# A change to a kernel

A Trainium2 kernel in raw Bass for eight cores. Each change is traced through the code before it is run; then its result is given, and at the end why.

## The inputs

From the reference program:

~~~python
kernel_name = 'mk_decoder_preln_d1_seqx_r8_2d7449'
~~~

The reference program's inputs, by name, type and shape, before any split over the cores:

~~~text
x: float32 [2, 256, 512]
ctx_4096: float32 [2, 512, 512]
L0_attn_norm_w: float32 [512]
L0_attn_in_proj_w: float32 [18560, 512]
L0_attn_conv_w: float32 [10240, 4]
L0_attn_conv_b: float32 [10240]
L0_attn_dt_bias: float32 [128]
L0_attn_A_log: float32 [128]
L0_attn_Dp: float32 [128]
L0_attn_gnorm_w: float32 [8192]
L0_attn_out_proj_w: float32 [512, 8192]
L0_xattn_x1_scale: float32 [1]
L0_xattn_x1_zp: float32 [1]
L0_xattn_x2_scale: float32 [1]
L0_xattn_x2_zp: float32 [1]
L0_ffn_W_up: float32 [512, 512]
L0_ffn_gate_w: float32 [4, 512]
L0_ffn_expert_bias: float32 [4]
L0_ffn_lora_A: float32 [4, 8, 512]
L0_ffn_lora_B: float32 [4, 512, 8]
~~~

## The kernel

This version passes the check below. Parts that the changes do not touch are left out, as marked.

~~~python
from contextlib import ExitStack
import numpy as np
import concourse.bass as bass
from concourse import mybir
P = 128
D_MODEL = 512
HALF = D_MODEL // 2
KT = D_MODEL // P
SEQS, SEQ = 2, 256
CORES = 8
OWN = SEQS * SEQ // CORES
WIN = SEQ
HIST = WIN - OWN
GROUPS = 8
LAST = GROUPS - 1
WARM_UP = 44
FIRST_WARM_UP = 56
GCH = 1024
PAIRS = GCH // P
BLOCK = GCH // 2
HB = 8
HD = 64
DUO = 4 * HD
DUOS = PAIRS // 2
# ... lines 25 to 28 left out
QRAW = 5
TAPS = 4
CONVS = 2 + PAIRS
EPS = 1e-5
EXPERTS, RANK = 4, 8
LORA = EXPERTS * RANK
NZ = LORA + EXPERTS
ROUND = float(2 ** 23)
MID = 128.0
# ... lines 38 to 43 left out
def past(eng, s, count):
    if count > 0:
        eng.wait_ge(s, count)
class Steps:
    def __init__(self, sem, names):
        self.sem, self.names, self.made = sem, list(names), 0
    def did(self, ins, name):
        assert self.names[self.made] == name, (self.names[self.made], name)
        self.made += 1
        ins.then_inc(self.sem, 1)
    def until(self, name):
        return self.sem, self.names.index(name) + 1
def decoder_program(nc, x_win, live_in, w_hid, w_bc, w_gate, w_dt, conv_tab, d_tab, gn_tab, nw_tab, dtb_tab,
                    alog_tab, w_out, ctx_in, w_up, w_z, lora_b, consts, acs_rows, out):
    with ExitStack() as stack:
        def sem(name):
            return stack.enter_context(nc.semaphore(name))
        top = [(nc.sbuf_base + 63) // 64 * 64]
        def put(name, shape, dt=F32, at=top):
            size = int(np.prod(shape[1:])) * (2 if dt == BF16 else 4)
            t = nc.alloc_sbuf_tensor_at(name, shape, dt, offset=at[0])
            at[0] += (size + 31) // 32 * 32
            return t
        ident = put("ident", [P, P])
        ident_bf = put("ident_bf", [P, P], BF16)
        pair = put("pair", [P, P])
# ... lines 70 to 79 left out
        gn_all = put("gn_all", [P, GROUPS, PAIRS])
        d_all = put("d_all", [P, GROUPS, HB])
        cst = put("cst", [P, 8])
# ... lines 83 to 97 left out
        eacs_col = put("eacs_col", [P, GROUPS, HB])
# ... lines 99 to 114 left out
        acc = put("acc", [OWN, D_MODEL], at=early)
        n_t = put("n_t", [OWN, D_MODEL], at=early)
        col = put("col", [OWN, D_MODEL], at=early)
        nrm = put("nrm", [OWN, D_MODEL], at=early)
        assert early[0] <= top[0]
        bc_raw = put("bc_raw", [P, 2, 2, D_MODEL])
        hid_raw = put("hid_raw", [P, HRAW, 4, D_MODEL])
        gate_raw = put("gate_raw", [P, QRAW, GCH])
        wo_raw = put("wo_raw", [P, QRAW, 2, D_MODEL])
        w_hi = put("w_hi", [P, WRING, D_MODEL], F32R)
        w_lo = put("w_lo", [P, WRING, D_MODEL], F32R)
# ... lines 126 to 131 left out
        hcf = put("hcf", [P, 2, DUOS, 2, 4 * HD])
        rows = put("rows", [P, 2, HB, OWN])
        dec = put("dec", [P, HB, OWN])
        mix = put("mix", [P, HB, OWN])
        skip = put("skip", [P, HB, OWN])
        thg = put("thg", [P, BLOCK])
        gate = put("gate", [P, BLOCK])
        y_old = put("y_old", [P, BLOCK])
        y_sum = put("y_sum", [P, BLOCK])
# ... lines 141 to 147 stand in the diff
        lvl2 = put("lvl2", [P, KT, D_MODEL], BF16)
# ... lines 149 to 166 stand in the diff
        hit = put("hit", [OWN, EXPERTS])
        turn = put("turn", [OWN, EXPERTS])
        zm = put("zm", [OWN, LORA])
        zm_t = put("zm_t", [LORA, OWN])
        res = put("res", [P, HALF])
# ... lines 172 to 174 left out
        ps_p = [bank("ps_p0"), bank("ps_p1")]
        ps_t = [bank("ps_t0"), bank("ps_t1")]
        ps_g, ps_s, ps_d, ps_o = bank("ps_g"), bank("ps_s"), bank("ps_d"), bank("ps_o")
# ... lines 178 to 191 left out
        stored = sem("stored")
        pool_pre = Steps(sem("pool_pre"), (
# ... lines 194 to 196 left out
        vec_pre = Steps(sem("vec_pre"), (
# ... lines 198 to 202 left out
        act_pre = Steps(sem("act_pre"), (
            "warm", "hf0", "hf1", "hhi0", "hhi1", "conv_half", "exp_a", "abs", "ex", "fex", "acs_twice", "eacs_twice"))
        pe_pre = Steps(sem("pe_pre"), ("turn_h0", "turn_h1", "dt", "tables"))
# ... lines 206 to 213 left out
        hcf_made = sem("hcf_made")
# ... lines 215 to 223 left out
        yold_made = sem("yold_made")
        ydiag_made = sem("ydiag_made")
        yold_scaled = sem("yold_scaled")
        ysum_made = sem("ysum_made")
        yg_made = sem("yg_made")
        gate_projected = sem("gate_projected")
        gate_tanh = sem("gate_tanh")
        gate_made = sem("gate_made")
        ssq_made = sem("ssq_made")
        ss_summed = sem("ss_summed")
        ss_kept = sem("ss_kept")
        rstd_made = sem("rstd_made")
        y_turned = sem("y_turned")
# ... lines 237 to 243 stand in the diff
        lvl2_made = sem("lvl2_made")
        pe_tail = Steps(sem("pe_tail"), ("col", "joined", "lvl1_turned", "row", "x", "n_turned", "z", "zm_turned",
                                         "ffn"))
# ... lines 247 to 254 stand in the diff
            return SLOTS * g + 1 + d
        def slots(body, start=0):
            for g in range(start, GROUPS + 2):
                for i in range(SLOTS):
                    body(g, i, SLOTS * g + i)
        def tiles_of(k):
            g, i = divmod(k, SLOTS)
            if not has(g):
# ... lines 263 to 270 left out
        def turn_bank(g, at):
            return ps_t[at % 2]
        DUO3, BC, DUO0, DUO1, YT, DUO2 = range(6)
        block = stack.enter_context(nc.Block())
        @block.sync
        def _(sp):
            def load_bc(g):
                past(sp, proj_made, slot(g - 2, -1) + 1)
                sp.dma_start(bc_raw[:, g % 2], w_bc[g]).then_inc(bc_in[g % 2], 16)
            def load_hid(g, half):
# ... lines 281 to 283 left out
                sp.dma_start(hid_raw[:, m % HRAW], w_hid[m]).then_inc(hid_in[m % HRAW], 16)
            def load_gate(g):
                first = 0 if g == 0 else KT * g + QRAW - KT
                for n in range(first, min(KT * (g + 1) + QRAW - KT, KT * GROUPS)):
                    past(sp, gate_projected, n - QRAW + 1)
                    sp.dma_start(gate_raw[:, n % QRAW], w_gate[n]).then_inc(gate_in[n % QRAW], 16)
            def load_wo(g):
                first = 0 if g == 0 else 4 * g + QRAW - 4
                for n in range(first, min(4 * (g + 1) + QRAW - 4, 4 * GROUPS)):
                    past(sp, out_made, n - QRAW + 1)
                    sp.dma_start(wo_raw[:, n % QRAW], w_out[n]).then_inc(wo_in[n % QRAW], 16)
            def load_rows(g):
                past(sp, diff_made, g - 1)
                for b in range(2):
                    src = acs_rows[2 * g + b:2 * g + b + 1].to_broadcast([OWN, HB, OWN])
                    sp.dma_start(rows[b * OWN:(b + 1) * OWN, g % 2], src).then_inc(rows_in[g % 2], 16)
            for b in range(2):
                sp.dma_start(xt[:, b], x_win[b * P:(b + 1) * P]).then_inc(x_in[b], 16)
            load_bc(0)
            sp.dma_start(wdt[:], w_dt).then_inc(wdt_in, 16)
# ... lines 304 to 310 left out
            sp.wait_ge(*vec_pre.until("acs_own"))
            sp.dma_start(acs_rows.rearrange("b h t -> (b h) t"), acs_h[:, HIST:WIN]).then_inc(rows_out, 16)
            sp.wait_ge(rows_out, 16)
            load_rows(0)
            load_rows(1)
            for g in range(1, GROUPS + 1):
                if has(g):
                    load_gate(g)
                if has(g + 1):
# ... lines 320 to 322 left out
                if has(g + 1):
                    load_bc(g + 1)
                    load_hid(g + 1, 1)
                    load_rows(g + 1)
                if g == 1:
                    sp.wait_ge(*pool_pre.until("residual"))
                    sp.dma_start(ctx_raw[:], ctx_in).then_inc(ctx_loaded, 16)
                if g == 4:
# ... lines 331 to 338 stand in the diff
            pool_pre.did(nc.gpsimd.memset(half_f[:], -0.5), "half")
            for ap, name in ((ident, "zero_ident"), (ident_bf, "zero_ident_bf"), (pair, "zero_pair")):
                pool_pre.did(nc.gpsimd.memset(ap[:], 0.0), name)
            pool_pre.did(nc.gpsimd.memset(upper[:], 1.0), "ones_upper")
            pool_pre.did(nc.gpsimd.memset(one_row[:], 1.0), "one_row")
# ... lines 344 to 347 left out
            for ap, name in ((ident, "ident"), (ident_bf, "ident_bf")):
                pool_pre.did(nc.gpsimd.affine_select(out=ap[:], in_=ap[:], compare_op=ALU.not_equal, fill=1.0, base=0,
                                                     pattern=[[-1, P]], channel_multiplier=1), name)
            for n, base in enumerate((0, OWN, -OWN)):
                pool_pre.did(nc.gpsimd.affine_select(out=pair[:], in_=pair[:], compare_op=ALU.not_equal, fill=1.0,
                                                     base=base, pattern=[[-1, P]], channel_multiplier=1), f"pair{n}")
                pool.wait_ge(*pool_pre.until(f"pair{n}"))
# ... lines 355 to 357 left out
            for b in range(2):
                own = slice(b * OWN, (b + 1) * OWN)
# ... lines 360 to 390 left out
            def skip_mixed(g):
                pool.wait_ge(dt_mixed, g + 1)
                pool.wait_ge(skip_made, g + 1)
                nc.gpsimd.tensor_tensor(mix[:], mix[:], skip[:], ALU.add).then_inc(mix_made, 1)
# ... lines 395 to 423 left out
            for n in range(2):
                pool.wait_ge(*vec_tail.until(f"var{n}"))
# ... lines 426 to 428 left out
        def _(act):
            act.dma_start(nw[:], nw_tab).then_inc(nw_in, 16)
            act.dma_start(live[:], live_in.to_broadcast([P, WIN])).then_inc(dt_tabs_in, 16)
# ... lines 432 to 447 left out
            for k in range(2):
                act_pre.did(nc.scalar.activation(h_f[:, k, :], ps_t[0][:, k * WIN:(k + 1) * WIN], ACT.Copy,
                                                 scale=nw[:, k:k + 1]), f"hf{k}")
# ... lines 451 to 461 left out
            def tap(g, i, k):
# ... lines 463 to 469 left out
                for c, at, to, n in parts:
                    ins = nc.scalar.activation(cacc[:, k % 2, to:to + n], src[:, at:at + n], ACT.Identity,
                                               bias=conv_all[:, g, c, TAPS:TAPS + 1],
                                               scale=conv_all[:, g, c, TAPS - 1:TAPS])
                ins.then_inc(tapped, 1)
            def tanh_conv(i, k):
                act.wait_ge(conved, 6 * (k + 1))
                n = WIN + OWN if i == 0 else 2 * WIN
                nc.scalar.activation(ps_p[k % 2][:, 0:n], cacc[:, k % 2, 0:n], ACT.Tanh).then_inc(conv_tanh, 1)
            def keep_cb_old(g):
                act.wait_ge(cb_made, g + 1)
                past(act, yold_made, g)
                nc.scalar.copy(cb_old[:].rearrange("j t i -> j (t i)"), ps_t[BC % 2][:, 0:2 * OWN]
                               ).then_inc(cb_old_made, 1)
            def decay(g):
                act.wait_ge(diff_made, g + 1)
                nc.scalar.activation(dec[:], dec[:], ACT.Relu, scale=-1.0).then_inc(fall_made, 1)
                act.wait_ge(fall_made, g + 1)
                nc.scalar.activation(dec[:], dec[:], ACT.Exp, scale=-1.0).then_inc(decay_made, 1)
            def tanh_gate(g):
                act.wait_ge(gate_projected, KT * (g + 1))
# ... lines 491 to 499 stand in the diff
                    act.wait_ge(ctx_loaded, 16)
                nc.scalar.activation(ctx_raw[:, k], ctx_raw[:, k], ACT.Relu, scale=inv[:, 1:2], bias=cst[:, 3:4]
                                     ).then_inc(ctx_scaled, 1)
            def context_levels(k):
                act.wait_ge(ctx_rounded, k + 1)
                nc.scalar.activation(lvl2[:, k], ctx_raw[:, k], ACT.Identity, bias=unround[:, 0:1]
                                     ).then_inc(lvl2_made, 1)
            def step_sizes():
                act.wait_ge(*pe_pre.until("dt"))
                act_pre.did(nc.scalar.activation(dt_abs[:], ps_o[:, 0:WIN], ACT.Abs, bias=dtb[:, 0:1]), "abs")
                act.wait_ge(*act_pre.until("abs"))
                act_pre.did(nc.scalar.activation(ex[:], dt_abs[:], ACT.Exp, scale=-1.0), "ex")
            def factors():
                act.wait_ge(*vec_pre.until("acs_own"))
                act_pre.did(nc.scalar.activation(fex[:], acs_h[:, 0:HIST], ACT.Exp, scale=-1.0,
                                                 bias=acs_h[:, HIST - 1:HIST]), "fex")
                own = acs_h[:, HIST:WIN].unsqueeze(1).to_broadcast([P, 2, OWN])
                act_pre.did(nc.scalar.activation(colsrc[:, 0], own, ACT.Copy), "acs_twice")
                act_pre.did(nc.scalar.activation(colsrc[:, 2], own, ACT.Exp), "eacs_twice")
            def step(g, i, k):
# ... lines 520 to 524 left out
                if k == 0:
                    for dst, src in ((gn_all, gn_tab), (cst, consts.to_broadcast([P, 8]))):
                        act.dma_start(dst[:], src).then_inc(late_tabs_in, 16)
                    for b in range(2):
                        act.dma_start(d_all[b * OWN:(b + 1) * OWN], d_tab[b:b + 1].to_broadcast([OWN, GROUPS, HB])
# ... lines 530 to 532 left out
                if i == 2 and has(g):
# ... lines 534 to 536 left out
                if i == 3 and has(g - 1):
# ... lines 538 to 540 left out
                if has(g):
                    tanh_conv(i, k)
                if i == (4 if g == LAST else 3) and has(g):
                    tanh_gate(g)
                if i == 3 and has(g) and g:
                    decay(g)
                if k == SLOTS:
                    decay(0)
                if k == 2:
                    factors()
# ... lines 551 to 564 stand in the diff
                nc.tensor.matmul(dst, hi, h_hi[:, k, :], start=first, stop=False)
                nc.tensor.matmul(dst, lo, h_hi[:, k, :], start=False, stop=False)
                return nc.tensor.matmul(dst, hi, h_lo[:, k, :], start=False, stop=last)
            def keep_warm(bank, n):
                for _ in range(n):
                    nc.tensor.matmul(bank[:, 0:P], ident_bf[:], ident_bf[:], start=True, stop=True)
            pe.wait_ge(*pool_pre.until("ident_bf"))
            keep_warm(ps_g, FIRST_WARM_UP)
            pe.wait_ge(*pool_pre.until("ident"))
            for b in range(2):
                pe.wait_ge(*vec_pre.until(f"hs{b}"))
                for k in range(KT):
                    at = (k % 2) * WIN + b * P
                    ins = nc.tensor.transpose(ps_t[k // 2][:, at:at + P], hs[:, b, k * P:(k + 1) * P], ident[:])
# ... lines 579 to 632 left out
            def turn_duo(g, d, at):
                k = slot(g, d)
                pe.wait_ge(silu_made, k + 1)
                if at == DUO3:
                    past(pe, yt_kept, g)
                    past(pe, hcf_made, DUOS * g + 1)
                elif at == DUO0:
                    past(pe, hcf_made, DUOS * g)
# ... lines 641 to 643 left out
                else:
                    pe.wait_ge(hcf_made, DUOS * g + 2)
                for c in range(2):
                    for t in range(2):
                        ins = nc.tensor.transpose(ps_t[at % 2][:, (2 * c + t) * P:(2 * c + t + 1) * P],
                                                  hid[:, k % 2, t, c * P:(c + 1) * P], ident[:])
                ins.then_inc(turned, 1)
# ... lines 651 to 657 stand in the diff
                    for b, part in enumerate(rows):
                        dst = ps_s[b * OWN:(b + 1) * OWN, at].rearrange("i (d c) -> i d c", c=DUO)
# ... lines 660 to 670 stand in the diff
                        own = slice(b * OWN, (b + 1) * OWN)
# ... lines 672 to 679 stand in the diff
                    n = KT * g + k
                    pe.wait_ge(gate_in[n % QRAW], 16 * (n // QRAW + 1))
                    for b in range(2):
                        ins = nc.tensor.matmul(ps_g[b * OWN:(b + 1) * OWN, :], h_f[:, k, HIST:WIN],
                                               gate_raw[:, n % QRAW, b * BLOCK:(b + 1) * BLOCK],
                                               start=(k == 0), stop=(k == KT - 1))
                    ins.then_inc(gate_projected, 1)
            def turn_y(g):
                pe.wait_ge(yg_made, g + 1)
                pe.wait_ge(hcf_made, DUOS * (g + 1) + (1 if has(g + 1) else 0))
# ... lines 690 to 704 stand in the diff
                                               wo_raw[:, n % QRAW, b, :], start=(s == 0), stop=(s == 3))
                    ins.then_inc(out_made, 1)
            def column_sums():
                pe.wait_ge(lvl2_made, KT)
                past(pe, silu_made, SLOTS * GROUPS)
                for k in range(KT):
                    ins = nc.tensor.matmul(ps_p[1][0:OWN, :], ones_bf[:], lvl2[:, k, :], start=(k == 0),
                                           stop=(k == KT - 1))
                pe_tail.did(ins, "col")
            def step(g, i, k):
                c = g - 1
                if k == 0:
                    project_steps()
                if has(g):
                    project(g, i, k)
                if i == 0:
# ... lines 721 to 742 stand in the diff
                        turn_duo(g, 0, DUO0)
                if i == 3:
                    if has(g):
                        project_gate(g)
                    if g == 0:
                        turn_duo(g, 0, DUO0)
# ... lines 749 to 765 stand in the diff
            keep_warm(ps_p[0], WARM_UP // 2)
            pe.wait_ge(out_added, GROUPS)
# ... lines 768 to 777 stand in the diff
                ins = nc.tensor.matmul(ps_t[1][0:OWN, 0:1], lvl1_t[:, k, :], ones_bf[:, 0:1], start=(k == 0),
                                       stop=(k == KT - 1))
            pe_tail.did(ins, "row")
            for k in range(KT):
                ins = nc.tensor.matmul(ps_g[0:OWN, :], lvl1_t[:, k, :], lvl2[:, k, :], start=(k == 0),
                                       stop=(k == KT - 1))
            pe_tail.did(ins, "x")
            keep_warm(ps_s, WARM_UP // 4)
            halves = [(slice(b * OWN, (b + 1) * OWN), slice(b * HALF, (b + 1) * HALF)) for b in range(2)]
            pe.wait_ge(*vec_tail.until("acc"))
            for to, c in halves:
                nc.tensor.matmul(ps_s[to, 0:HALF], ident[0:OWN, 0:OWN], acc[:, c], start=True, stop=False)
            keep_warm(ps_p[0], WARM_UP // 4)
            pe.wait_ge(*vec_tail.until("nrm"))
            for k in range(KT):
                ins = nc.tensor.transpose(ps_t[0][:, k * OWN:(k + 1) * OWN], nrm[:, k * P:(k + 1) * P],
                                          ident[0:OWN, 0:OWN])
            pe_tail.did(ins, "n_turned")
            pe.wait_ge(*act_tail.until("nt_kept"))
            pe.wait_ge(ffn_in, 48)
            for k in range(KT):
                ins = nc.tensor.matmul(ps_d[0:OWN, 0:NZ], n_tt[:, k, :], wz[:, k, :], start=(k == 0),
# ... lines 800 to 809 stand in the diff
            pe_tail.did(ins, "ffn")
        @block.vector
        def _(dve):
            def after(steps, name):
                dve.wait_ge(*steps.until(name))
            for b in range(2):
# ... lines 816 to 820 left out
                vec_pre.did(nc.vector.tensor_scalar(ms_e[:, b:b + 1], mv[:, b, 1:2], 1.0 + EPS, EPS * EPS, ALU.mult,
                                                    ALU.add), f"ms{b}")
            vec_pre.did(nc.vector.tensor_scalar_add(var_e[:], mv[:, 1, 1:2], EPS), "var")
            for b in range(2):
                after(pool_pre, f"scale{b}")
# ... lines 826 to 840 left out
            def conv(g, i, k):
                dve.wait_ge(tapped, k + 1)
                src = ps_p[k % 2]
                for j in range(1, TAPS):
                    for t in range(2):
# ... lines 846 to 854 left out
                        nc.vector.scalar_tensor_tensor(
                            out=dst, in0=seen, scalar=conv_all[:, g, c, TAPS - 1 - j:TAPS - j], in1=dst,
                            op0=ALU.mult, op1=ALU.add).then_inc(conved, 1)
            def silu(k):
# ... lines 859 to 861 left out
                if i == 0:
# ... lines 863 to 865 left out
                    for dst, a, z in parts:
                        ins = nc.vector.scalar_tensor_tensor(out=dst, in0=th[:, a:z], scalar=1.0,
                                                             in1=cacc[:, k % 2, a:z], op0=ALU.add, op1=ALU.mult)
                else:
# ... lines 870 to 873 left out
                    for to, at, n in low if i <= 2 else ((0, 0, WIN),):
                        ins = nc.vector.scalar_tensor_tensor(
# ... lines 876 to 878 left out
            def keep_hid(g, d, at):
                dve.wait_ge(turned, slot(g, d) + 1)
                past(dve, ydiag_made, g - 1)
                nc.vector.tensor_tensor(
                    hcf[:, g % 2, d].rearrange("t c (h p) -> t (c h) p", h=4),
                    ps_t[at % 2][:].rearrange("t (s p) -> t s p", s=8),
                    f_tab[:, g, d].rearrange("t c h -> t (c h)").unsqueeze(2).to_broadcast([P, 8, HD]), ALU.mult
                ).then_inc(hcf_made, 1)
            def keep_cb(g):
# ... lines 888 to 890 left out
                past(dve, cb_mixed, g)
                nc.vector.tensor_tensor(cb[:], ps_t[BC % 2][:, 2 * P:2 * P + OWN], causal[:], ALU.mult
                                        ).then_inc(cb_made, 1)
            def mix_cb(g):
                dve.wait_ge(decay_made, g + 1)
                dve.wait_ge(cb_made, g + 1)
                past(dve, ydiag_made, g)
                nc.vector.tensor_tensor(mix[:], dec[:], cb[:].unsqueeze(1).to_broadcast([P, HB, OWN]), ALU.mult
                                        ).then_inc(cb_mixed, 1)
            def outputs(g):
                dve.wait_ge(yold_made, g + 1)
                nc.vector.tensor_tensor(y_old[:].rearrange("i (h p) -> i h p", h=HB),
                                        ps_s[:].rearrange("i (h p) -> i h p", h=HB),
                                        eacs_col[:, g, :].unsqueeze(2).to_broadcast([P, HB, HD]), ALU.mult
                                        ).then_inc(yold_scaled, 1)
                dve.wait_ge(ydiag_made, g + 1)
                dve.wait_ge(yold_scaled, g + 1)
                nc.vector.tensor_tensor(y_sum[:], ps_d[:], y_old[:], ALU.add).then_inc(ysum_made, 1)
                dve.wait_ge(ysum_made, g + 1)
                dve.wait_ge(gate_made, g + 1)
# ... lines 911 to 916 stand in the diff
                if g == 0:
                    dve.wait_ge(late_tabs_in, 16 * 4)
                nc.vector.tensor_tensor(
                    y_t[:].rearrange("c s b i -> c (s b) i"), ps_t[YT % 2][:].rearrange("c (s i) -> c s i", s=8),
                    gn_all[:, g, :].unsqueeze(2).to_broadcast([P, 8, OWN]), ALU.mult).then_inc(yt_kept, 1)
            def silu_gate(g):
                dve.wait_ge(gate_tanh, g + 1)
                past(dve, yg_made, g)
                nc.vector.scalar_tensor_tensor(out=gate[:], in0=thg[:], scalar=1.0, in1=ps_g[:], op0=ALU.add,
                                               op1=ALU.mult).then_inc(gate_made, 1)
            def keep_squares(g):
                dve.wait_ge(ss_summed, g + 1)
                past(dve, rstd_made, g)
                nc.vector.tensor_scalar(ss_g[:], ps_d[:, 0:1], 1.0 / GCH, 4 * EPS, ALU.mult, ALU.add
                                        ).then_inc(ss_kept, 1)
            def add_out(g):
                dve.wait_ge(out_made, 4 * (g + 1))
                dve.wait_ge(rstd_made, g + 1)
                if g:
                    dve.wait_ge(out_added, g)
                else:
                    after(pool_pre, "residual")
                nc.vector.scalar_tensor_tensor(out=osum[:], in0=ps_o[:], scalar=rstd_g[:, 0:1], in1=osum[:],
                                               op0=ALU.mult, op1=ALU.add).then_inc(out_added, 1)
# ... lines 941 to 986 left out
            def tables():
                after(pe_pre, "tables")
                turned_f = [ps_s[:, j * P:(j + 1) * P].rearrange("t (g d h) -> t g d h", d=DUOS, h=4) for j in range(3)]
                vec_pre.did(nc.vector.tensor_copy(f_tab[:, :, :, 0, :], turned_f[0]), "tab_f0")
                for b in range(2):
                    duos = slice(2 * b, 2 * b + 2)
                    vec_pre.did(nc.vector.tensor_copy(f_tab[:, :, duos, 1, :], turned_f[1 + b][:, :, duos, :]),
                                f"tab_f{b + 1}")
                for j, (tab, src) in enumerate(((acs_col, ps_s[:, 3 * P:4 * P]), (dt_col, ps_d[:, 0:P]),
                                                (eacs_col, ps_d[:, P:2 * P]))):
                    for b in range(2):
                        own = slice(b * OWN, (b + 1) * OWN)
                        vec_pre.did(nc.vector.tensor_copy(
                            tab[own], src[own, :].rearrange("t (g b h) -> t g b h", b=2, h=HB)[:, :, b, :]),
                            f"tab_c{2 * j + b}")
                after(vec_pre, "tab_c5")
            def quant_scales():
# ... lines 1004 to 1009 stand in the diff
                after(scales, "s")
                scales.did(nc.vector.tensor_tensor(s12[:, 1:2], s12[:, 0:1], shift[:, 0:1], ALU.mult), "s_shift1")
                scales.did(nc.vector.tensor_tensor(s12[:, 2:3], s12[:, 0:1], shift[:, 1:2], ALU.mult), "s_shift2")
                after(scales, "s_shift2")
                scales.did(nc.vector.scalar_tensor_tensor(out=s12[:, 3:4], in0=s12[:, 1:2], scalar=float(D_MODEL),
                                                          in1=shift[:, 1:2], op0=ALU.mult, op1=ALU.mult), "s_both")
                for e in range(EXPERTS):
                    scales.did(nc.vector.memset(turn[:, e:e + 1], float(EXPERTS - e)), f"turn{e}")
                scales.did(nc.vector.memset(unround[:], -(ROUND + MID)), "unround")
                scales.did(nc.vector.memset(ones_bf[:], 1.0), "ones")
            def context_rounded(k):
                dve.wait_ge(ctx_scaled, k + 1)
                nc.vector.tensor_scalar(ctx_raw[:, k], ctx_raw[:, k], 255.0, ROUND, ALU.min, ALU.add
                                        ).then_inc(ctx_rounded, 1)
            def tail(ins, name):
                vec_tail.did(ins, name)
            def column_part():
                after(pe_tail, "col")
                tail(nc.vector.tensor_scalar(col[:], ps_p[1][0:OWN, :], s12[0:OWN, 1:2], s12[0:OWN, 3:4], ALU.mult,
                                             ALU.add), "col")
            def step(g, i, k):
                c = g - 1
                if k >= 1 and has((k - 1) // SLOTS):
                    silu(k - 1)
                if k == 0:
                    softplus_start()
# ... lines 1036 to 1048 stand in the diff
                if has(g):
                    conv(g, i, k)
                if k == 1:
                    softplus_log()
                if k == 2:
# ... lines 1054 to 1078 stand in the diff
                if i == 3 and has(g):
# ... lines 1080 to 1085 stand in the diff
                if i == 4:
                    if has(g):
                        keep_hid(g, 2, DUO2)
                    if 0 < g < LAST:
                        mix_cb(g)
            slots(step)
            def statistics(n, src):
                tail(nc.vector.bn_stats(stat2[:, n, :], src), f"stats{n}")
                after(vec_tail, f"stats{n}")
                tail(nc.vector.bn_aggr(mv2[:, n, :], stat2[:, n, :]), f"aggr{n}")
                after(vec_tail, f"aggr{n}")
                tail(nc.vector.tensor_scalar_add(var2[:, n:n + 1], mv2[:, n, 1:2], EPS), f"var{n}")
# ... lines 1098 to 1113 stand in the diff
            tail(nc.vector.tensor_scalar(rsum[:], ps_t[1][0:OWN, 0:1], s12[0:OWN, 2:3], None, ALU.mult), "rsum")
            after(vec_tail, "rsum")
            tail(nc.vector.tensor_scalar(acc[:], acc[:], rsum[:, 0:1], None, ALU.add), "acc_row")
            after(pe_tail, "x")
            after(vec_tail, "acc_row")
            tail(nc.vector.scalar_tensor_tensor(out=acc[:], in0=ps_g[0:OWN, :], scalar=s12[0:OWN, 0:1], in1=acc[:],
                                                op0=ALU.mult, op1=ALU.add), "acc")
            after(vec_tail, "acc")
            statistics(1, acc[:])
            tail(nc.vector.tensor_scalar(nrm[:], acc[:], mv2[:, 1, 0:1], rstd2[:, 1:2], ALU.subtract, ALU.mult), "nrm")
            after(pe_tail, "z")
            tail(nc.vector.tensor_tensor(logits[:], ps_d[0:OWN, LORA:NZ], cst[0:OWN, 4:8], ALU.add), "logits")
            after(vec_tail, "logits")
            tail(nc.vector.tensor_reduce(lmax[:], logits[:], AX_X, ALU.max), "lmax")
            after(vec_tail, "lmax")
            tail(nc.vector.scalar_tensor_tensor(out=hit[:], in0=logits[:], scalar=lmax[:, 0:1], in1=turn[:],
                                                op0=ALU.is_equal, op1=ALU.mult), "hit")
            after(vec_tail, "hit")
            tail(nc.vector.tensor_reduce(lmax[:], hit[:], AX_X, ALU.max), "first")
            after(vec_tail, "first")
            tail(nc.vector.tensor_scalar(hit[:], hit[:], lmax[:, 0:1], None, ALU.is_equal), "chosen")
# ... lines 1135 to 1139 left out
            tail(nc.vector.tensor_copy(zm_t[:], ps_t[1][0:LORA, 0:OWN]), "zm_t")
            after(pe_tail, "ffn")
            tail(nc.vector.tensor_copy(res[:], ps_s[:, 0:HALF]), "res")
# ... lines 1143 to 1180 left out
    for core in range(CORES):
        seq, part = divmod(core, SEQ // OWN)
        before = HIST - part * OWN
# ... lines 1184 to 1202 left out
~~~

## The check

Each version is built for the chip and then run in the instruction-level simulator with its race detector on. The run must end, and the outputs must be finite and agree with the reference within bounds. A version can fail by a data race, a semaphore race, a deadlock, NaN or inf, wrong values, a read of memory that it has not written, or a refusal by the build. The simulator fills memory that was never written with NaN and refuses most reads of bytes that still belong to an earlier tile.

## Change 1, to the kernel above

~~~diff
--- before.py
+++ after.py
@@ -141,7 +141,7 @@
         yg = put("yg", [P, BLOCK])
         ysq = put("ysq", [P, BLOCK])
         y_t = put("y_t", [P, 4, 2, OWN])
-        ssq = put("ssq", [P, 1])
+        ssq = put("ssq", [P, 2])
         ss_g = put("ss_g", [P, 1])
         rstd_g = put("rstd_g", [P, 1])
         osum = put("osum", [P, D_MODEL])
@@ -149,18 +149,17 @@
         wz = put("wz", [P, KT, NZ])
         lb = put("lb", [LORA, D_MODEL])
         ones_bf = put("ones_bf", [P, OWN], BF16)
-        inv = put("inv", [P, 2])
+        inv = put("inv", [P, 3])
         shift = put("shift", [P, 2])
         s12 = put("s12", [P, 4])
         unround = put("unround", [P, 1])
-        lvl1 = put("lvl1", [OWN, D_MODEL], BF16)
         lvl1_t = put("lvl1_t", [P, KT, OWN], BF16)
         rsum = put("rsum", [OWN, 1])
         stat2 = put("stat2", [OWN, 2, 6])
         mv2 = put("mv2", [OWN, 2, 2])
         var2 = put("var2", [OWN, 2])
         rstd2 = put("rstd2", [OWN, 2])
-        aff = put("aff", [OWN, 2])
+        aff = put("aff", [OWN, 3])
         n_tt = put("n_tt", [P, KT, OWN])
         logits = put("logits", [OWN, EXPERTS])
         lmax = put("lmax", [OWN, 1])
@@ -237,7 +236,7 @@
         yt_kept = sem("yt_kept")
         out_made = sem("out_made")
         out_added = sem("out_added")
-        scales = Steps(sem("scales"), ("inv0", "inv1", "shift0", "shift1", "s", "s_shift1", "s_shift2", "s_both",
+        scales = Steps(sem("scales"), ("inv0", "inv1", "ninv0", "shift0", "shift1", "s", "s_shift1", "s_shift2", "s_both",
                                        "turn0", "turn1", "turn2", "turn3", "unround", "ones"))
         ctx_scaled = sem("ctx_scaled")
         ctx_rounded = sem("ctx_rounded")
@@ -247,8 +246,8 @@
         act_tail = Steps(sem("act_tail"), ("acc", "affine", "lvl1_kept", "nt_kept"))
         pool_tail = Steps(sem("pool_tail"), ("rstd0", "rstd1"))
         vec_tail = Steps(sem("vec_tail"), (
-            "col", "stats0", "aggr0", "var0", "aff0", "aff1", "aff2", "clamped", "lvl1", "acc_col", "rsum", "acc_row",
-            "acc", "stats1", "aggr1", "var1", "nrm", "logits", "lmax", "hit", "first", "chosen", "zm", "zm_t", "res"))
+            "stats0", "aggr0", "var0", "naff", "aff0", "aff1", "col", "lvl1", "acc_col", "rsum", "acc_row", "acc",
+            "stats1", "aggr1", "var1", "nrm", "logits", "lmax", "hit", "first", "chosen", "zm", "zm_t", "res"))
         def has(g):
             return 0 <= g < GROUPS
         def slot(g, d):
@@ -331,8 +330,7 @@
                     for dst, src in ((wup, w_up), (wz, w_z), (lb, lora_b)):
                         sp.dma_start(dst[:], src).then_inc(ffn_in, 16)
             sp.wait_ge(*vec_tail.until("res"))
-            for b in range(2):
-                sp.dma_start(out[:, b * HALF:(b + 1) * HALF], res[b * OWN:(b + 1) * OWN]).then_inc(stored, 16)
+            sp.dma_start(out[:, 0:HALF], res[0:OWN]).then_inc(stored, 16)
             sp.wait_ge(stored, 32)
         @block.gpsimd
         def _(pool):
@@ -491,9 +489,12 @@
                 past(act, gate_made, g)
                 nc.scalar.activation(thg[:], ps_g[:], ACT.Tanh, scale=0.5).then_inc(gate_tanh, 1)
             def squares(g):
-                act.wait_ge(yg_made, g + 1)
-                past(act, ss_summed, g)
-                nc.scalar.activation(ysq[:], yg[:], ACT.Square, accum_out=ssq[:]).then_inc(ssq_made, 1)
+                for j in range(2 if g == LAST else 1):
+                    act.wait_ge(yg_made, g + 1 + j)
+                    past(act, ss_summed, g)
+                    c = slice(j * DUO, (j + 1) * DUO) if g == LAST else slice(0, BLOCK)
+                    nc.scalar.activation(ysq[:, c], yg[:, c], ACT.Square, accum_out=ssq[:, j:j + 1]
+                                         ).then_inc(ssq_made, 1)
             def context_scaled(k):
                 if k == 0:
                     act.wait_ge(*scales.until("ones"))
@@ -551,14 +552,16 @@
             slots(step)
             act.wait_ge(*vec_tail.until("stats0"))
             act_tail.did(nc.scalar.copy(acc[:], ps_p[0][0:OWN, :]), "acc")
-            act.wait_ge(*vec_tail.until("aff2"))
-            act_tail.did(nc.scalar.activation(n_t[:], ps_p[0][0:OWN, :], ACT.Identity, scale=aff[:, 0:1],
+            act.wait_ge(*vec_tail.until("aff1"))
+            act_tail.did(nc.scalar.activation(n_t[:], ps_p[0][0:OWN, :], ACT.Relu, scale=aff[:, 0:1],
                                               bias=aff[:, 1:2]), "affine")
             act.wait_ge(*pe_tail.until("lvl1_turned"))
-            act_tail.did(nc.scalar.copy(lvl1_t[:].rearrange("d k t -> d (k t)"),
-                                        ps_t[0][:, 0:KT * OWN // 2].bitcast(BF16)), "lvl1_kept")
+            act_tail.did(nc.scalar.activation(lvl1_t[:].rearrange("d k t -> d (k t)"), ps_t[0][:, 0:KT * OWN],
+                                              ACT.Identity, bias=unround[:, 0:1]), "lvl1_kept")
             act.wait_ge(*pe_tail.until("n_turned"))
             act_tail.did(nc.scalar.copy(n_tt[:].rearrange("d k t -> d (k t)"), ps_t[0][:, 0:KT * OWN]), "nt_kept")
+            act.wait_ge(*vec_tail.until("res"))
+            act.dma_start(out[:, HALF:D_MODEL], res[OWN:P]).then_inc(stored, 16)
         @block.tensor
         def _(pe):
             def three(dst, hi, lo, k, first, last):
@@ -651,7 +654,7 @@
             def from_old(g, duos=(0, 1)):
                 pe.wait_ge(cb_old_made, g + 1)
                 pe.wait_ge(hcf_made, DUOS * g + 2 + duos[-1] + 1)
-                past(pe, yold_scaled, g)
+                past(pe, yold_scaled, g + duos[0])
                 n = len(duos) * DUO
                 at = slice(duos[0] * DUO, duos[0] * DUO + n)
                 for t, rows in ((0, (slice(0, P),) * 2), (1, (slice(OWN, P), slice(0, OWN)))):
@@ -660,11 +663,10 @@
                         ins = nc.tensor.matmul(dst, cb_old[part, t, :],
                                                hcf[part, g % 2, 2 * b + duos[0]:2 * b + duos[-1] + 1, t, :],
                                                start=(t == 0), stop=(t == 1))
-                if duos[-1] == 1:
-                    ins.then_inc(yold_made, 1)
+                ins.then_inc(yold_made, 1)
             def among_own(g, heads=range(HB)):
                 pe.wait_ge(mix_made, g + 1)
-                past(pe, ysum_made, g)
+                past(pe, ysum_made, g + heads[0] // 4)
                 past(pe, ss_kept, g if g == LAST else g - 1)
                 for h in heads:
                     for b in range(2):
@@ -672,8 +674,7 @@
                         ins = nc.tensor.matmul(ps_d[own, h * HD:(h + 1) * HD], mix[own, h, :],
                                                hcf[own, g % 2, 2 * b + h // 4, 1, (h % 4) * HD:(h % 4 + 1) * HD],
                                                start=True, stop=True)
-                if heads[-1] == HB - 1:
-                    ins.then_inc(ydiag_made, 1)
+                ins.then_inc(ydiag_made, 1)
             def project_gate(g):
                 past(pe, gate_made, g)
                 for k in range(KT):
@@ -690,15 +691,26 @@
                 for s in range(4):
                     ins = nc.tensor.transpose(ps_t[YT % 2][:, s * P:(s + 1) * P], yg[:, s * P:(s + 1) * P], ident[:])
                 ins.then_inc(y_turned, 1)
+            def turn_last_y(j):
+                pe.wait_ge(yg_made, LAST + 1 + j)
+                pe.wait_ge(hcf_made, DUOS * LAST + 3)
+                past(pe, yt_kept, LAST + j)
+                for s in (2 * j, 2 * j + 1):
+                    ins = nc.tensor.transpose(ps_t[1][:, s * P:(s + 1) * P], yg[:, s * P:(s + 1) * P], ident[:])
+                ins.then_inc(y_turned, 1)
             def sum_squares(g):
-                pe.wait_ge(ssq_made, g + 1)
-                pe.wait_ge(ysum_made, g + 1)
-                nc.tensor.matmul(ps_d[:, 0:1], pair[:], ssq[:], start=True, stop=True).then_inc(ss_summed, 1)
+                halves = 2 if g == LAST else 1
+                pe.wait_ge(ssq_made, g + halves)
+                pe.wait_ge(ysum_made, g + halves)
+                for j in range(halves):
+                    ins = nc.tensor.matmul(ps_d[:, 0:1], pair[:], ssq[:, j:j + 1], start=(j == 0),
+                                           stop=(j == halves - 1))
+                ins.then_inc(ss_summed, 1)
             def project_out(g, parts=range(4)):
-                pe.wait_ge(yt_kept, g + 1)
                 past(pe, out_added, g)
                 for s in parts:
                     n = 4 * g + s
+                    pe.wait_ge(yt_kept, g + 1 + (s // 2 if g == LAST else 0))
                     pe.wait_ge(wo_in[n % QRAW], 16 * (n // QRAW + 1))
                     for b in range(2):
                         ins = nc.tensor.matmul(ps_o[b * OWN:(b + 1) * OWN, :], y_t[:, s, b, :],
@@ -721,22 +733,26 @@
                     if has(g - 2) and g - 2 < LAST - 1:
                         sum_squares(g - 2)
                         project_out(g - 2)
-                    if g - 2 == LAST:
-                        project_out(LAST, range(1))
-                        sum_squares(LAST)
-                        project_out(LAST, range(1, 4))
                     if has(c):
                         turn_duo(c, 3, DUO3)
+                    if c == LAST:
+                        keep_warm(ps_p[0], WARM_UP // 4)
+                        from_old(LAST, (1,))
+                        among_own(LAST, range(HB // 2, HB))
+                        turn_last_y(0)
+                        project_out(LAST, range(1))
+                        turn_last_y(1)
+                        project_out(LAST, range(1, 2))
+                        sum_squares(LAST)
+                        project_out(LAST, range(2, 4))
+                        column_sums()
                 if i == 1:
-                    if has(c):
-                        from_old(c, (1,) if c == LAST else (0, 1))
-                        among_own(c, range(HB // 2, HB) if c == LAST else range(HB))
+                    if has(c) and c < LAST:
+                        from_old(c)
+                        among_own(c)
                     if has(g) and g:
                         products_bc(g)
                 if i == 2:
-                    if c == LAST:
-                        column_sums()
-                        keep_warm(ps_p[0], WARM_UP // 4)
                     if g == 0:
                         products_bc(g)
                     elif has(g):
@@ -749,17 +765,16 @@
                         turn_tables()
                     if has(g):
                         turn_duo(g, 1, DUO1)
-                    if has(c):
+                    if has(c) and c < LAST:
                         turn_y(c)
-                    if c == LAST:
-                        keep_warm(ps_p[0], WARM_UP // 4)
                 if i == 4:
                     if g == LAST:
                         sum_squares(c)
+                        project_out(c, range(2))
                     if has(g):
                         turn_duo(g, 2, DUO2)
                     if g == LAST:
-                        project_out(c)
+                        project_out(c, range(2, 4))
                         from_old(g, (0,))
                         among_own(g, range(HB // 2))
             slots(step)
@@ -768,10 +783,9 @@
             pe_tail.did(nc.tensor.matmul(ps_p[0][0:OWN, :], pair[:, 0:OWN], osum[:], start=True, stop=True), "joined")
             keep_warm(ps_s, WARM_UP * 3 // 2)
             pe.wait_ge(*vec_tail.until("lvl1"))
-            turned_bf = ps_t[0][:, 0:KT * OWN // 2].bitcast(BF16)
             for k in range(KT):
-                ins = nc.tensor.transpose(turned_bf[:, k * OWN:(k + 1) * OWN], lvl1[:, k * P:(k + 1) * P],
-                                          ident_bf[0:OWN, 0:OWN])
+                ins = nc.tensor.transpose(ps_t[0][:, k * OWN:(k + 1) * OWN], n_t[:, k * P:(k + 1) * P],
+                                          ident[0:OWN, 0:OWN])
             pe_tail.did(ins, "lvl1_turned")
             pe.wait_ge(*act_tail.until("lvl1_kept"))
             for k in range(KT):
@@ -800,10 +814,11 @@
                                        stop=(k == KT - 1))
             pe_tail.did(ins, "z")
             for k in range(KT):
+                if k == KT - 1:
+                    pe.wait_ge(*vec_tail.until("zm"))
+                    pe_tail.did(nc.tensor.transpose(ps_t[1][0:LORA, 0:OWN], zm[:], ident[0:OWN, 0:OWN]), "zm_turned")
                 for to, c in halves:
                     nc.tensor.matmul(ps_s[to, 0:HALF], n_tt[:, k, :], wup[:, k, c], start=False, stop=False)
-            pe.wait_ge(*vec_tail.until("zm"))
-            pe_tail.did(nc.tensor.transpose(ps_t[1][0:LORA, 0:OWN], zm[:], ident[0:OWN, 0:OWN]), "zm_turned")
             pe.wait_ge(*vec_tail.until("zm_t"))
             for to, c in halves:
                 ins = nc.tensor.matmul(ps_s[to, 0:HALF], zm_t[:], lb[:, c], start=False, stop=True)
@@ -911,6 +926,31 @@
                 past(dve, y_turned, g)
                 past(dve, ssq_made, g)
                 nc.vector.tensor_tensor(yg[:], y_sum[:], gate[:], ALU.mult).then_inc(yg_made, 1)
+            def last_old(j):
+                dve.wait_ge(yold_made, LAST + 1 + j)
+                c, h = slice(j * DUO, (j + 1) * DUO), slice(4 * j, 4 * j + 4)
+                nc.vector.tensor_tensor(y_old[:, c].rearrange("i (h p) -> i h p", h=4),
+                                        ps_s[:, c].rearrange("i (h p) -> i h p", h=4),
+                                        eacs_col[:, LAST, h].unsqueeze(2).to_broadcast([P, 4, HD]), ALU.mult
+                                        ).then_inc(yold_scaled, 1)
+            def last_sum(j):
+                c = slice(j * DUO, (j + 1) * DUO)
+                dve.wait_ge(ydiag_made, LAST + 1 + j)
+                dve.wait_ge(yold_scaled, LAST + 1 + j)
+                nc.vector.tensor_tensor(y_sum[:, c], ps_d[:, c], y_old[:, c], ALU.add).then_inc(ysum_made, 1)
+                dve.wait_ge(ysum_made, LAST + 1 + j)
+                dve.wait_ge(gate_made, LAST + 1)
+                dve.wait_ge(y_turned, LAST)
+                dve.wait_ge(ssq_made, LAST)
+                nc.vector.tensor_tensor(yg[:, c], y_sum[:, c], gate[:, c], ALU.mult).then_inc(yg_made, 1)
+            def keep_last_y(j):
+                dve.wait_ge(y_turned, LAST + 1 + j)
+                dve.wait_ge(out_made, 4 * LAST)
+                nc.vector.tensor_tensor(
+                    y_t[:, 2 * j:2 * j + 2].rearrange("c s b i -> c (s b) i"),
+                    ps_t[1][:, j * DUO:(j + 1) * DUO].rearrange("c (s i) -> c s i", s=4),
+                    gn_all[:, LAST, 4 * j:4 * j + 4].unsqueeze(2).to_broadcast([P, 4, OWN]), ALU.mult
+                ).then_inc(yt_kept, 1)
             def keep_y(g):
                 dve.wait_ge(y_turned, g + 1)
                 past(dve, out_made, 4 * g)
@@ -1004,6 +1044,8 @@
                 dve.wait_ge(late_tabs_in, 16 * 4)
                 scales.did(nc.vector.reciprocal(inv[:, 0:1], cst[:, 0:1]), "inv0")
                 scales.did(nc.vector.reciprocal(inv[:, 1:2], cst[:, 2:3]), "inv1")
+                after(scales, "inv0")
+                scales.did(nc.vector.tensor_scalar_mul(inv[:, 2:3], inv[:, 0:1], -1.0), "ninv0")
                 scales.did(nc.vector.tensor_scalar(shift[:, 0:1], cst[:, 1:2], -1.0, MID, ALU.mult, ALU.add), "shift0")
                 scales.did(nc.vector.tensor_scalar(shift[:, 1:2], cst[:, 3:4], -1.0, MID, ALU.mult, ALU.add), "shift1")
                 scales.did(nc.vector.tensor_tensor(s12[:, 0:1], cst[:, 0:1], cst[:, 2:3], ALU.mult), "s")
@@ -1036,13 +1078,11 @@
                 if k == 3:
                     factors()
                 if i == 4:
-                    if c == LAST:
-                        keep_y(c)
                     if g == LAST:
                         mix_cb(g)
                     elif has(g):
                         silu_gate(g)
-                    if has(c) and c < LAST:
+                    if has(c) and c < LAST - 1:
                         keep_y(c)
                     if g == LAST:
                         keep_squares(c)
@@ -1054,25 +1094,32 @@
                     keep_cb(g)
                     softplus_end()
                 if i == 0:
-                    if has(g - 2) and g - 2 != LAST - 1:
+                    if has(g - 2) and g - 2 < LAST - 1:
                         keep_squares(g - 2)
-                    if has(c):
+                    if has(c) and c < LAST:
                         keep_hid(c, 3, DUO3)
                     if c == LAST:
                         silu_gate(c)
+                        last_old(0)
+                        keep_hid(c, 3, DUO3)
+                        last_sum(0)
+                        last_old(1)
+                        keep_last_y(0)
+                        last_sum(1)
                         add_out(LAST - 1)
+                        keep_last_y(1)
+                        keep_squares(LAST)
+                        add_out(LAST)
                     if c == 0:
                         mix_cb(c)
                         quant_scales()
                 if i == 1:
                     if has(g) and g:
                         keep_cb(g)
-                    if g - 2 == LAST:
-                        column_part()
-                    if has(g - 2) and g - 2 != LAST - 1:
+                    if has(g - 2) and g - 2 < LAST - 1:
                         add_out(g - 2)
                 if i == 2:
-                    if has(c):
+                    if has(c) and c < LAST:
                         outputs(c)
                     if has(g) and g > 0:
                         keep_hid(g, 0, DUO0)
@@ -1080,6 +1127,8 @@
                     if g == 0:
                         tables()
                         keep_hid(g, 0, DUO0)
+                    if g == LAST:
+                        keep_y(c)
                     keep_hid(g, 1, DUO1)
                     if 1 <= g <= KT:
                         context_rounded(g - 1)
@@ -1098,16 +1147,15 @@
                 after(pool_tail, f"rstd{n}")
             after(pe_tail, "joined")
             statistics(0, ps_p[0][0:OWN, :])
+            tail(nc.vector.tensor_tensor(aff[:, 2:3], rstd2[:, 0:1], inv[0:OWN, 2:3], ALU.mult), "naff")
             tail(nc.vector.tensor_tensor(aff[:, 0:1], rstd2[:, 0:1], inv[0:OWN, 0:1], ALU.mult), "aff0")
-            after(vec_tail, "aff0")
-            tail(nc.vector.scalar_tensor_tensor(out=aff[:, 1:2], in0=mv2[:, 0, 0:1], scalar=-1.0, in1=aff[:, 0:1],
-                                                op0=ALU.mult, op1=ALU.mult), "aff1")
-            after(vec_tail, "aff1")
-            tail(nc.vector.tensor_tensor(aff[:, 1:2], aff[:, 1:2], cst[0:OWN, 1:2], ALU.add), "aff2")
+            after(vec_tail, "naff")
+            tail(nc.vector.scalar_tensor_tensor(out=aff[:, 1:2], in0=mv2[:, 0, 0:1], scalar=aff[:, 2:3],
+                                                in1=cst[0:OWN, 1:2], op0=ALU.mult, op1=ALU.add), "aff1")
+            column_part()
             after(act_tail, "affine")
-            tail(nc.vector.tensor_scalar(n_t[:], n_t[:], 0.0, 255.0, ALU.max, ALU.min), "clamped")
-            after(vec_tail, "clamped")
-            tail(nc.vector.tensor_scalar(lvl1[:], n_t[:], ROUND, -(ROUND + MID), ALU.add, ALU.add), "lvl1")
+            tail(nc.vector.tensor_scalar(n_t[:], n_t[:], ROUND, ROUND + 255.0, ALU.add, ALU.min), "lvl1")
+            after(vec_tail, "col")
             after(act_tail, "acc")
             tail(nc.vector.tensor_tensor(acc[:], acc[:], col[:], ALU.add), "acc_col")
             after(pe_tail, "row")
~~~

### Trace

1. Hunks in order.
 - `ssq` becomes [P,2], `inv` [P,3], `aff` [OWN,3]; `lvl1` is removed.
 - `scales` gains "ninv0" in third place. `vec_tail` is reordered: "naff" in, "aff2" and "clamped" out, "col" after "aff1".
 - The second half of `out` is stored from the ACT queue, on the same `stored`.
 - `squares(LAST)` is split in two. The affine becomes Relu, and `lvl1_kept` becomes an fp32 read of `ps_t[0]` with bias `unround`.
 - `from_old` and `among_own` increment on every call; `past` counts gain `duos[0]` and `heads[0] // 4`.
 - `turn_last_y` is new, on `ps_t[1]`. `sum_squares` and `project_out` get halves.
 - PE steps: all of LAST's end moves to g=8, i=0. `project_out(6)` is split around `turn_duo(7,2)`.
 - Tail PE: fp32 transposes of `n_t`; "zm_turned" moves inside the up-projection loop.
 - DVE: `last_old`, `last_sum` and `keep_last_y` are new. `keep_y(6)` moves to g=7, i=3. The tail is reworked.

2. Slot numbers. `slot(g, d)` is SLOTS*g+1+d. The steps use i = 0..4, and `silu_made` finishes at `SLOTS * GROUPS`; with four duos per group SLOTS is 5. Thus slot(7,3)=39, and g=8, i=0 is k=40.

3. Step g=7, i=3. DVE runs `keep_y(6)` before `keep_hid(7,1)`. Does PE need `keep_hid(7,1)` before `turn_y(6)`? PE issues `project_gate(7)`, `turn_duo(7,1)`, then `turn_y(6)`, which waits yg_made 7 (`outputs(6)` at i=2) and hcf_made 28+1=29 (`keep_hid(7,0)` at i=2). Neither needs hcf 30. `turn_duo(7,1)` needs silu_made 38, from `silu(37)` at the start of DVE's same step; its remaining guard (lines 641 to 643) is left out and unchanged. `keep_y(6)` needs out_made 24, from `project_out(5)` at g=7, i=0. No cycle.

4. Step g=7, i=4. PE: `sum_squares(6)` needs ssq_made 7 and ysum_made 7. `project_out(6, range(2))` needs yt_kept 7 (now from i=3) and out_added 6 (`add_out(5)` at g=7, i=1). Neither depends on `turn_duo(7,2)`, which follows. Then `from_old(7,(0,))` needs hcf_made 28+2+0+1=31, which is `keep_hid(7,2)`, and yold_scaled 7. It reads duos 0 and 2, both kept by 31. `among_own(7, 0..3)` needs mix_made 8, ysum_made 7 and ss_kept 7. DVE's i=4 order is `mix_cb(7)`, `keep_squares(6)`, `conv`, `keep_hid(7,2)`, consistent with PE's order. After this, yold_made = 8 and ydiag_made = 8.

5. Do the extra increments satisfy older waits early? `keep_cb_old` waits at most yold_made 7, `mix_cb` ydiag_made 7, `keep_hid` 6, `silu_gate` yg_made 7. All are met by groups 0 to 6 alone, as those still add one per group. Only the new helpers wait for 8 and 9.

6. Step g=8, i=0, both queues by hand.
 PE: T3 `turn_duo(7,3)`; warm; F1 `from_old(7,(1,))` (hcf 32, yold_scaled 8); A1 `among_own` (ysum 8); `turn_last_y(0)` (yg 8, hcf 31, yt_kept 7); P0 (yt_kept 8, out_added 7); `turn_last_y(1)` (yg 9, yt_kept 8); P1; S (ssq 9, ysum 9); P2, P3 (yt_kept 9); column sums.
 DVE: `silu(39)`; `silu_gate(7)`; `last_old(0)` (yold 8, available); `keep_hid(7,3)` (T3, giving hcf 32); `last_sum(0)` (ydiag 8, giving ysum 8, yg 8); `last_old(1)` (yold 9 from F1); `keep_last_y(0)` (y_turned 8, out_made 28, giving yt_kept 8); `last_sum(1)` (ydiag 9 from A1, giving yg 9); `add_out(6)` (out_made 28, rstd 7, giving out_added 7); `keep_last_y(1)` (y_turned 9); `keep_squares(7)` (ss_summed 8); `add_out(7)` (out_made 32, rstd 8).
 Does P0's wait on out_added 7 close a cycle? `add_out(6)` needs A1 and `turn_last_y(0)` through its predecessors, and both precede P0. `keep_last_y(1)` needs `turn_last_y(1)`, after P0, and DVE is already past `add_out(6)`. S needs ACT's two squares, which need yg 8 and 9. P2 needs yt_kept 9, issued before DVE blocks on S. Every wait has its source earlier. ACT's call to `squares` and the Pool's `rstd` are left out; no printed ACT operation at g=8 waits on a later PE step.

7. PSUM, bank by bank. `ps_s`: `last_old(0)` reads before F1 (yold_scaled 8). `ps_d`: `last_sum(0)` reads before A1 (ysum 8), and `last_sum(1)` before S (ysum 9). `ps_t[1]`: `keep_hid(7,2)` is finished at hcf 31; ACT's `keep_cb_old(7)` is ordered by cb_old_made 8 inside `from_old`; `turn_last_y(1)` waits for yt_kept 8. YT is 4, so `turn_y` used bank 0, and `keep_last_y` reads `ps_t[1]`, matching `turn_last_y`. `ps_o`: P0 waits for out_added 7. `ps_p[0]` for the warm-up: T3 already waited for silu_made 40. `ps_p[1]`: `column_sums` waits for the same 40.

8. Flags. The Trainium skill says a `first_mm` clears bits over the bank and written quadrants, not data. F1's start therefore leaves half 0's data intact, and that group is closed and read. S uses start at j=0 and accumulates j=1 in the same column: the sum of both halves.

9. SBUF. `yg`, `y_sum` and `y_old` halves are disjoint. `last_sum` waits for y_turned 7 and ssq_made 7, covering the previous readers of `yg`. `keep_last_y` waits for out_made 28, so `y_t` is free, and writes s=2j,2j+1; `project_out` waits for 8+s//2. `gn_all[:, LAST, 4j:4j+4]` is the (s b) order of the whole version. `ssq` columns: j=0 waits for ss_summed 7.

10. `ninv0`. It waits for "inv0" and lies before "s" in list and code. `inv[:, 2:3]` is read as `naff` far later, after `after(scales, "s")` has covered it. List and code agree for the tail too: stats0, aggr0, var0, naff, aff0, aff1, col, lvl1, acc_col. ACT's wait on "aff1" counts "aff0" as well.

11. Values. bias = mean·(−rstd·inv)+cst1, the old formula regrouped. Relu replaces the lower clamp. `n_t + ROUND` then min with ROUND+255 rounds before clamping at an integer, which yields the same integer. Is 2^23+k safe through the transpose? The skill says a transpose writes the input dtype uncast, so fp32 stays exact; ACT adds −(2^23+128), giving −128..127, exact in bf16. `unround` is [P,1], covers all 128 partitions of the read, and ACT waited for "ones" earlier.

12. Tail order. `column_part` reads `ps_p[1]` while ACT reads `ps_p[0]`: different banks. `acc_col` waits for "col" and ACT's "acc". The fp32 transposes fill `ps_t[0][:, 0:256]`, within one bank, after `keep_hid(7,3)`; "n_turned" follows PE's wait on "lvl1_kept". "zm_turned" writes `ps_t[1]` after "row" was read (rsum precedes acc, nrm and zm), leaving the `ps_s` accumulation untouched. "zm" needs only "z", which precedes it.

13. Store. SP and ACT each wait for "res" and add 16; SP waits for 32. Could 32 be met early? The total is exactly 32, so both DMAs must finish. The columns of `out` are disjoint, and each `res` half matches its columns.

14. Weighing. No fault is found. The riskiest access is `turn_last_y(1)` writing `ps_t[1]` while DVE may read the first half; `past(pe, yt_kept, LAST + j)` closes it. Residual risk lies in the left-out ACT and Pool step bodies. The forecast is a pass.

Verdict before the run: it passes the check (chance of passing: 88 in 100).

### Result

The version passed the check. It also gave the right result on a Trainium2 chip.

## Why change 1 passed

A near version failed with a data race:

~~~text
RaceCondition: Single-core race (core 0)
READ(col_98) without proper synchronization with prior op WRITE(col_98) which is DVE instruction #514, but this READ is only synchronized with DVE instructions through #513.
Prior Instruction I-4392 : DVE TensorScalarPtr wait:S[pe_tail]>=1 out=[dt.float32@col_98_set:[[512, 64], [1, 512]]] in=[dt.float32@ps_p1_set:[[512, 64], [1, 512]], dt.float32@s12_134_set+1:[[4, 64], [1, 1]], dt.float32@s12_134_set+3:[[4, 64], [1, 1]]] op0=AluOpType.mult reverse0=False op1=AluOpType.add reverse1=False apply_transpose=False is_tensor_scalar_addr=False is_scalar_tensor_tensor=False is_tensor_tensor_scan=False negate_second_output=False  update:S[vec_tail]++1
[cut]
~~~

From that version to this one:

~~~diff
--- before.py
+++ after.py
@@ -1156,4 +1156,5 @@
             after(act_tail, "affine")
             tail(nc.vector.tensor_scalar(n_t[:], n_t[:], ROUND, ROUND + 255.0, ALU.add, ALU.min), "lvl1")
+            after(vec_tail, "col")
             after(act_tail, "acc")
             tail(nc.vector.tensor_tensor(acc[:], acc[:], col[:], ALU.add), "acc_col")
~~~

The easiest place to break was `col`. The passing kernel lists "col" first in `vec_tail`, so later waits such as `after(vec_tail, "aff0")` covered it long before "acc_col". Change 1 puts `column_part()` after "aff1". In the near version, between it and the reader stand only `after(act_tail, "affine")`, the "lvl1" instruction and `after(act_tail, "acc")`. ACT's affine waits for "aff1", count 6, so it carries nothing about "col", count 7.

The line that holds is `after(vec_tail, "col")`, before `nc.vector.tensor_tensor(acc[:], acc[:], col[:], ALU.add)`.

The near version differs by that line alone. Its message reports a READ of `col_98` after a WRITE by DVE #514, ordered only through #513. The printed writer waits on `pe_tail` for 1, reads `ps_p1` and updates `vec_tail`: it is `column_part`. The reader is likely "acc_col"; #513 is likely "aff1".

The message does not state the deciding rule but applies it: queue order alone does not order a same-engine read after a write. The Trainium skill's VectorE page agrees, but it also measured that one intervening DVE op removes the stale read. Here "lvl1" intervenes, so harm on a chip is unclear (near version on a chip: not run).

The trace in hindsight. The forecast was right. Step 12 decided it: "`acc_col` waits for "col" and ACT's "acc"". It closed the risk without saying that both ACT waits leave "col" uncovered, and step 14 ranked another access, `turn_last_y(1)`, as riskiest.

Step 5 is false at "Only the new helpers wait for 8 and 9": the existing `squares` waits `act.wait_ge(yg_made, g + 1 + j)`, that is 8 and 9 for LAST, as step 6 itself says.

Steps 3 and 6 rested partly on left-out lines: the `turn_duo` guard for DUO1, ACT's call to `squares`, and the Pool's `rstd`. The pass settles these doubts for this build; the chip run adds that the result was right there.

To carry over. When a producer moves later in a counted list on one engine, recheck which waits still reach its count before its reader. A round trip through another engine covers only what that engine's waits cover.
